# A change to a kernel

A Trainium2 kernel in raw Bass for eight cores. Each change is traced through the code before it is run; then its result is given, and at the end why.

## The inputs

The reference program's inputs, by name, type and shape, before any split over the cores:

~~~text
x: float32 [2, 1024, 256]
cond_1024: float32 [2, 256]
L0_cond_wi: float32 [256, 256]
L0_cond_ni: float32 [256]
L0_cond_wf: float32 [256, 256]
L0_cond_nf: float32 [256]
L0_cond_wg: float32 [256, 256]
L0_cond_ng: float32 [256]
L0_cond_wo: float32 [256, 256]
L0_cond_no_: float32 [256]
L0_cond_gn: float32 [256]
L0_cond_wm1: float32 [2048, 256]
L0_cond_nm1: float32 [256]
L0_cond_wm2: float32 [256, 1024]
L0_cond_nm2: float32 [1024]
L0_cond_wa0: float32 [256, 256]
L0_cond_na0: float32 [256]
L0_cond_wa1: float32 [1792, 256]
L0_cond_na1: float32 [256]
L0_cond_wa2: float32 [256, 896]
L0_cond_na2: float32 [896]
L0_cond_wa3: float32 [1536, 256]
L0_cond_ba3: float32 [1536]
L0_cond_na3: float32 [256]
L0_cond_wr: float32 [1536]
L0_cond_wa4: float32 [1536, 1536]
L0_cond_ba4: float32 [1536]
L0_cond_na4: float32 [1536]
L1_cond_Wqkv: float32 [256, 768]
L1_cond_bqkv: float32 [768]
L1_cond_Wproj: float32 [256, 256]
L1_cond_bproj: float32 [256]
L1_cond_W1: float32 [256, 1024]
L1_cond_b1: float32 [1024]
L1_cond_W2: float32 [1024, 256]
L1_cond_b2: float32 [256]
L1_cond_Wt: float32 [256, 1536]
L1_cond_bt: float32 [1536]
L1_cond_g1: float32 [256]
L1_cond_be1: float32 [256]
L1_cond_g2: float32 [256]
L1_cond_be2: float32 [256]
L2_cond_g1: float32 [256]
L2_cond_w_ada1: float32 [512, 256]
L2_cond_b_ada1: float32 [512]
L2_cond_w_qkv: float32 [768, 256]
L2_cond_b_qkv: float32 [768]
L2_cond_w_proj: float32 [256, 256]
L2_cond_b_proj: float32 [256]
L2_cond_g2: float32 [256]
L2_cond_w_ada2: float32 [512, 256]
L2_cond_b_ada2: float32 [512]
L2_cond_w_fc1: float32 [1024, 256]
L2_cond_b_fc1: float32 [1024]
L2_cond_w_fc2: float32 [256, 1024]
L2_cond_b_fc2: float32 [256]
L3_cond_norm1_w: float32 [256]
L3_cond_film1_w: float32 [256, 512]
L3_cond_film1_b: float32 [512]
L3_cond_q_w: float32 [256, 256]
L3_cond_q_b: float32 [256]
L3_cond_k_w: float32 [256, 256]
L3_cond_k_b: float32 [256]
L3_cond_v_w: float32 [256, 256]
L3_cond_v_b: float32 [256]
L3_cond_proj_w: float32 [256, 256]
L3_cond_proj_b: float32 [256]
L3_cond_norm2_w: float32 [256]
L3_cond_film2_w: float32 [256, 512]
L3_cond_film2_b: float32 [512]
L3_cond_mlp_w1: float32 [256, 1024]
L3_cond_mlp_b1: float32 [1024]
L3_cond_mlp_w2: float32 [1024, 256]
L3_cond_mlp_b2: float32 [256]
~~~

## The kernel

This version passes the check below. Parts that the changes do not touch are left out, as marked.

~~~python
from contextlib import ExitStack
import numpy as np
import concourse.bass as bass
from concourse import mybir
F32 = mybir.dt.float32
BF16 = mybir.dt.bfloat16
ACT = mybir.ActivationFunctionType
ALU = mybir.AluOpType
AX = mybir.AxisListType
NCORES, BATCHES = 8, 2
GROUP = NCORES // BATCHES
P = 128
B, L, D = 1, 1024, 256
T = B * L // P
CT = 4
CH = T // CT
CW = CT * P
# ... lines 18 to 23 left out
H, HD = 16, 16
HG = 4
NG = B * H // HG
OUT6 = 6 * D
ADA_H = 64 * ((int(D * 4.0 * 2 / 3) + 255) // 64)
BANK = 512
MAGIC = 1.5 * 2.0 ** 23
def ranges(items):
    at, out = 0, {}
# ... lines 33 to 40 left out
W0, W0_COLS = ranges([("wi", KD * D), ("wf", KD * D), ("wg", KD * D), ("wo", KD * D),
                      ("up", KD * 2 * HID), ("down", KH * D)])
WL, WL_COLS = ranges([("qkv", KD * 3 * D), ("proj", KD * D), ("up", KD * HID), ("down", KH * D)])
VECS, VEC_LEN = ranges([
# ... lines 45 to 53 left out
LAYER_ROWS = [("L0_ni", "L0_nm2"), ("L1_vb", "L1_vb"), ("L2_vb", "L2_b_fc1"), ("L3_v_b", "L3_mlp_b2")]
# ... lines 55 to 62 left out
PMAX = 8
ROW_LOADS = 16 * (B + 1)
STACKS = 3
# ... lines 66 to 71 stand in the diff
WIDE_AT = 2 * KD * L + 2 * T * D
AHEAD_AT = RAW_AT - CT * (D + 24)
FIRST_WEIGHTED_AT = 3 * T * D
class Count:
    def __init__(self, sem):
        self.sem, self.base = sem, 0
    def upto(self, n):
        return self.sem, self.base + n
class Counts:
# ... lines 81 to 87 left out
    def close(self, **reached):
        for n, k in reached.items():
            self._all[n].base += k
class Chain:
    def __init__(self, count):
        self.sem, self.n = count.sem, 0
    def mark(self, ins):
        ins.then_inc(self.sem, 1)
        self.n += 1
    def settle(self, eng):
        eng.wait_ge(self.sem, self.n)
    def link(self, eng, ins):
        self.mark(ins)
        self.settle(eng)
class Memory:
    pass
def keep_warm(nc, m, bank, n):
    for _ in range(n):
        nc.tensor.transpose(m.ps[:, bank * BANK:bank * BANK + P], m.ident[:, :], m.ident[:, :])
def load_table(nc, m, act, function):
    m.act_chain.link(act, nc.scalar.activation(m.first_act[:, :], m.ones[:, 0:1], function))
def over_tiles(row, tiles=CT):
    return row.unsqueeze(1).to_broadcast([row.shape[0], tiles, row.shape[-1]])
class Arena:
    def __init__(self, whole):
        self.whole, self.at = whole, 0
    def f32(self, *shape):
        return self._take(shape, F32)
    def bf16(self, *shape):
        return self._take(shape, BF16)
    def _take(self, shape, dt):
# ... lines 119 to 127 left out
        if len(shape) > 1:
            names = " ".join(f"d{i}" for i in range(len(shape)))
            ap = ap.rearrange(f"p ({names}) -> p {names}", **{f"d{i}": s for i, s in enumerate(shape)})
        return ap
def condition(nc, m, S, io):
    c_in, c_later_in, na0_in, small_in, x_in, flags_in, rows_in = S("c_in", "c_later_in", "na0_in", "small_in", "x_in", "flags_in", "rows_in")
    ident_ready, ones_ready, row_step, cols_ready, c_quant, c_turned = S(
# ... lines 135 to 147 stand in the diff
    w_small = a.f32(n_small)
    w_big = a.f32(ADA["wa4"][1])
# ... lines 150 to 164 left out
    spare = [m.w[:, n_small:n_small + piece], m.w[:, W0["wo"][0]:W0["wo"][0] + piece], m.w[:, W0["wo"][0] + piece:W0["wo"][0] + 2 * piece]]
# ... lines 166 to 175 left out
        at, n = VECS[name]
        return io["vecs"][at:at + n].partition_broadcast(B)
    def part(name):
        at, n = ADA[name]
# ... lines 180 to 208 left out
    with nc.Block() as block:
        @block.sync
        def _(sp):
            sp.dma_start(row_a[0:B, 0:D], io["c"]).then_inc(c_in.sem, 16)
            sp.dma_start(na0, vec("L0_na0")).then_inc(na0_in.sem, 16)
            def small_weight(i):
                at, n = ADA[SMALL[i]]
                sp.dma_start(w_small[:, at:at + n], io["ada_w"][:, at:at + n]).then_inc(small_w_in[i].sem, 16)
# ... lines 217 to 225 left out
            for i in range(pieces):
                if i == 0:
                    sp.dma_start(m.X[:, :, :], io["x"].rearrange("b (t p) d -> p (b t) d", p=P)).then_inc(x_in.sem, 16)
                at = n_small + i * piece
                if i < LAST:
                    sp.dma_start(big[i], io["ada_w"][:, at:at + piece]).then_inc(wa4_in[i].sem, 16)
                    continue
# ... lines 233 to 247 stand in the diff
            sp.wait_ge(*flags_in.upto(16))
        @block.gpsimd
        def _(pool):
# ... lines 251 to 267 left out
            pool.wait_ge(*bias_in.upto(16))
            scale_bias = halves(ba4)[:, :, 1, :]
            pool.tensor_scalar(scale_bias, scale_bias, 1.0, None, ALU.add).then_inc(shift_ready.sem, 1)
        @block.scalar
        def _(act):
            def weight_sum(i):
                w, t = part(SMALL[i])
                act.wait_ge(*small_w_in[i].upto(16))
                nc.scalar.activation(t, w, ACT.Abs, accum_out=absums[:, i:i + 1]).then_inc(absum.sem, 1)
            def small_signs(i):
                w, t = part(SMALL[i])
                act.wait_ge(*shifted.upto(i + 1))
                nc.scalar.activation(t, w, ACT.Sign, bias=m.unshift[:, :]).then_inc(ternary.sem, 1)
            def big_sum(at, arrived, j, cols):
                act.wait_ge(*arrived.upto(16))
                act.wait_ge(*absum.upto(len(SMALL) + at))
                nc.scalar.activation(junk_big[:, 0:cols.stop - cols.start], big[j][:, cols], ACT.Abs,
                                     accum_out=absums[:, 8 + at:9 + at]).then_inc(absum.sem, 1)
            def big_signs(i):
                act.wait_ge(*shifted.upto(len(SMALL) + i + 1))
                if i == 0:
                    act.wait_ge(*row_step.upto(STEPS["wa3", "product"] + 1))
                if i >= 3:
                    act.wait_ge(*ternary.upto(len(SMALL) + i - 2))
                nc.scalar.activation(big_t[i], big[i], ACT.Sign, bias=m.unshift[:, :]).then_inc(ternary.sem, 1)
            def squares(tag):
                k, src, tmp = ADA_IN_OUT[tag][0], INS[tag], OUTS[tag]
                begin(act, tag, "squares")
                nc.scalar.activation(tmp[0:B, 0:k], src[0:B, 0:k], ACT.Square, accum_out=st[0:B, 0:1]).then_inc(row_step.sem, 1)
# ... lines 297 to 321 left out
            big_sum(1, wa4_in[1], 1, slice(0, piece))
# ... lines 323 to 325 left out
            big_sum(2, wa4_in[2], 2, slice(0, piece))
            ints("wa3")
            act.wait_ge(*c_turned.upto(1))
            nc.scalar.activation(m.cond_ints, m.ps[:, C_TURN:C_TURN + KD], ACT.Copy, bias=-MAGIC).then_inc(cols_ready.sem, 1)
            big_sum(3, wa4_in[3], 3, slice(0, piece))
# ... lines 331 to 336 stand in the diff
                act.wait_ge(*w_shifted.upto(i + 1))
                nc.scalar.activation(w, raw, ACT.Sign, bias=m.unshift[:, :])
        @block.tensor
        def _(pe):
            pe.wait_ge(*ones_ready.upto(3))
            pe.wait_ge(*ident_ready.upto(2))
            def sums(cols, lo, hi, done):
                nc.tensor.matmul(m.ps[:, SUMS:SUMS + hi - lo], m.ones[:, :], cols[:, lo:hi], start=True, stop=True).then_inc(done.sem, 1)
# ... lines 345 to 349 left out
            def product(tag):
                k_in, n_out = ADA_IN_OUT[tag]
                begin(pe, tag, "product")
                kb = k_in // P
                pe.wait_ge(*ternary.upto(WIDX[tag] + 1))
                for c0 in range(0, n_out, BANK):
                    for k in range(kb):
                        cw_ = min(BANK, n_out - c0)
                        w = part(tag)[1][:, k * n_out + c0:k * n_out + c0 + cw_]
                        mm = nc.tensor.matmul(m.ps[0:B, c0:c0 + cw_], xT_u[:, k, :], w, start=(k == 0), stop=(k == kb - 1))
                mm.then_inc(row_step.sem, 1)
            def columns_product(tag):
                k_in, n_out = ADA_IN_OUT[tag]
                begin(pe, tag, "product")
                pe.wait_ge(*ternary.upto(WIDX[tag] + 1))
# ... lines 365 to 382 left out
            def params_product():
                begin(pe, "wa4", "product")
                last_ks = (2 * LAST, 2 * LAST + 1)
                for i in range(LAST):
# ... lines 387 to 389 left out
                    if i == LAST - 1:
                        pe.wait_ge(*w_absum.upto(len(W0_GATES)))
                        nc.tensor.matmul(m.ps[:, W_SUMS:W_SUMS + len(W0_GATES)], m.ones[:, :], w_absums[:, 0:len(W0_GATES)],
                                         start=True, stop=True).then_inc(w_sums_mm.sem, 1)
                        pe.wait_ge(*sides.upto(2))
                        piece_product([minus[:, n:n + 1] for n in range(2)], below)
                    pe.wait_ge(*ternary.upto(len(SMALL) + i + 1))
                    mm = piece_product([xT_u[:, k, 0:1] for k in (2 * i, 2 * i + 1)], big_t[i], first=(i == 0), last=(i == LAST - 1))
                mm.then_inc(row_step.sem, 1)
            pe.wait_ge(*absum.upto(1))
# ... lines 400 to 402 left out
            pe.wait_ge(*absum.upto(2))
# ... lines 404 to 407 left out
            pe.wait_ge(*absum.upto(4))
# ... lines 409 to 419 left out
            pe.wait_ge(*absum.upto(len(SMALL) + pieces + 1))
            pe.wait_ge(*dve_absum.upto(1))
# ... lines 422 to 425 left out
        def _(dve):
            mark, settle, link = dve_chain.mark, lambda: dve_chain.settle(dve), lambda i: dve_chain.link(dve, i)
            def weight_scales(lo, hi):
                dve.wait_ge(*scales_mm.upto({0: 1, 1: 2, 2: 3}[lo]))
                for i in range(lo, hi):
                    k, n = ADA_IN_OUT[SMALL[i]]
                    mark(nc.vector.tensor_scalar(wmean[:, i:i + 1], m.ps[:, SUMS + i - lo:SUMS + i - lo + 1],
                                                 1.0 / (k * n), 1e-5, ALU.mult, ALU.max))
                settle()
                nc.vector.reciprocal(wscale[:, lo:hi], wmean[:, lo:hi]).then_inc(scales.sem, 1)
            def small_shift(i):
                w, _ = part(SMALL[i])
                dve.wait_ge(*scales.upto(min(i + 1, 3)))
                nc.vector.tensor_scalar(w, w, wscale[:, i:i + 1], MAGIC, ALU.mult, ALU.add).then_inc(shifted.sem, 1)
# ... lines 440 to 445 stand in the diff
                x = INS[tag][0:B, 0:k_in]
                begin(dve, tag, "mean")
# ... lines 448 to 452 left out
                nc.vector.tensor_reduce(st[0:B, 3:4], x, AX.X, ALU.max, apply_absolute_value=True).then_inc(row_step.sem, 1)
# ... lines 454 to 475 left out
            def weighted_columns():
# ... lines 477 to 485 left out
                nc.vector.tensor_reduce(cst[:, 0:2], col_tmp, AX.X, ALU.add).then_inc(row_step.sem, 1)
# ... lines 487 to 574 left out
            nc.vector.tensor_reduce(absums[:, 8 + pieces + 1:8 + N_SUMS], big[LAST][:, dve_tail], AX.X, ALU.add,
                                    apply_absolute_value=True).then_inc(dve_absum.sem, 1)
# ... lines 577 to 592 left out
            settle()
    S.close(rows_in=16, w_absum=len(W0_GATES), w_sums_mm=1, w_shifted=len(W0_GATES))
class RestWeights:
# ... lines 596 to 603 stand in the diff
        self.parts = [(i, at) for i, name in enumerate(W0_REST) for at in range(0, W0[name][1], self.SUM_COLS)]
        assert list(W0)[3:] == list(W0_REST)
    def raw(self, name):
# ... lines 607 to 620 stand in the diff
        mm.then_inc(self.sums_mm.sem, 1)
    def weight_scales(self, dve, bank):
        ch, mean = self.m.dve_chain, self.m.wmean
        dve.wait_ge(*self.sums_mm.upto(1))
        for i, name in enumerate(W0_REST):
            ch.mark(self.nc.vector.tensor_scalar(mean[:, 3 + i:4 + i], self.m.ps[:, bank + i:bank + i + 1], 1.0 / (P * W0[name][1]), 1e-5,
                                                 ALU.mult, ALU.max))
        ch.settle(dve)
# ... lines 629 to 636 stand in the diff
    def shift_near(self, act):
        act.wait_ge(*self.scales.upto(1))
        for name, part, of in self.NEAR:
            i, w = W0_REST.index(name), self.raw(name)[:, self.piece(name, part, of)]
            self.nc.scalar.activation(w, w, ACT.Copy, scale=self.scale[:, i:i + 1], bias=MAGIC).then_inc(self.shifted.sem, 1)
    def shift_far(self, pool):
        pool.wait_ge(*self.scales.upto(1))
        for name, part, of in self.FAR:
            i, w = W0_REST.index(name), self.raw(name)[:, self.piece(name, part, of)]
            pool.tensor_scalar(w, w, self.scale[:, i:i + 1], MAGIC, ALU.mult, ALU.add).then_inc(self.shifted_far.sem, 1)
    def signs(self, act, name, part, of):
        if (name, part, of) in self.NEAR:
            act.wait_ge(*self.shifted.upto(self.NEAR.index((name, part, of)) + 1))
        else:
            act.wait_ge(*self.shifted_far.upto(self.FAR.index((name, part, of)) + 1))
        piece = self.piece(name, part, of)
        at = W0[name][0]
# ... lines 654 to 660 stand in the diff
        self.nc, self.m, self.io = nc, m, io
        self.sv = a.f32(VEC_LEN - SMALL_FIRST)[0:B, :]
        assert a.at <= AHEAD_AT
        self.cw = a.f32(COND_COLS)
        two = lambda ap: ap.rearrange("b (i d) -> b i d", i=2)
        at = B * PMAX * D
        self.shift_1, self.scale_1 = (two(m.prow[0:B, at + i * 2 * D:at + (i + 1) * 2 * D]) for i in range(2))
        self.small = a.f32(16)
        spare = m.w[:, W0_COLS:]
# ... lines 670 to 674 left out
        at, n = COND[name]
        cols = n // KD
# ... lines 677 to 689 left out
        at, n = COND[f"ada{i + 1}"]
        return self.cw[:, at:at + n], self.ada_t[:, i * n:(i + 1) * n]
    def magnitudes(self, act):
        act.wait_ge(*self.w_in.upto(16))
        for i in range(2):
            w = self.ada(i)[0]
            self.nc.scalar.activation(self.junk, w, ACT.Abs, accum_out=self.small[:, i:i + 1]).then_inc(self.absum.sem, 1)
            act.wait_ge(*self.absum.upto(i + 1))
    def sums(self, pe, bank):
        pe.wait_ge(*self.absum.upto(2))
        self.nc.tensor.matmul(self.m.ps[:, bank:bank + 2], self.m.ones[:, :], self.small[:, 0:2], start=True, stop=True).then_inc(self.sums_mm.sem, 1)
    def weight_scales(self, dve, bank):
# ... lines 702 to 705 left out
        self.nc.vector.reciprocal(self.small[:, 4:6], self.small[:, 2:4]).then_inc(self.scales.sem, 1)
# ... lines 707 to 717 left out
    def product(self, pe, j, bank):
        name, block = self.PARTS[j]
        if name == "Wt":
            x, cols = self.m.cond_cols[:, 1, :], slice(block * BANK, (block + 1) * BANK)
        else:
            x, cols = self.m.cond_cols[:, 0, :], slice(0, BANK)
        if name.startswith("ada"):
            pe.wait_ge(*self.ternary.upto(int(name[-1])))
            x = self.m.cond_ints
        out = self.m.ps[0:B, bank:bank + BANK]
        if not name.startswith("ada"):
            if j == 0:
                pe.wait_ge(*self.v_in.upto(16))
            bias = self.v("L1_bt" if name == "Wt" else f"L3_{name}_b")[:, block * BANK:(block + 1) * BANK]
            self.nc.tensor.matmul(out, self.m.ones[0:1, 0:B], bias, start=True, stop=False)
        for k in range(KD):
            mm = self.nc.tensor.matmul(out, x[:, k:k + 1], self.weight(name, k)[:, cols],
                                       start=(k == 0 and name.startswith("ada")), stop=(k == KD - 1))
        mm.then_inc(self.mm.sem, 1)
# ... lines 737 to 746 left out
    def read_row(self, act, j, bank):
        name = self.PARTS[j][0]
        act.wait_ge(*self.mm.upto(j + 1))
        scale = self.small[0:B, 5 + int(name[-1]):6 + int(name[-1])] if name.startswith("ada") else 1.0
        for h, (to, plus) in enumerate(self.targets(j)):
# ... lines 752 to 754 left out
        at, size = VECS[name]
# ... lines 756 to 759 left out
        mark, link = self.m.pool_chain.mark, lambda ins: self.m.pool_chain.link(pool, ins)
# ... lines 761 to 777 left out
    def done(self, pool):
        self.m.pool_chain.settle(pool)
        pool.memset(self.small[0:B, 15:16], 0.0).then_inc(self.step.sem, 1)
    def close(self, S):
        S.close(params_out=16)
# ... lines 783 to 786 left out
    at, n = PARAMS[f"L{layer}"]
# ... lines 788 to 790 left out
def load_weight_rows(sp, m, io, layer, rows_in):
    lo = VECS[LAYER_ROWS[layer][0]][0]
    hi = sum(VECS[LAYER_ROWS[layer][1]])
    sp.dma_start(m.srow[:, 0:hi - lo], io["vecs"][lo:hi].partition_broadcast(P)).then_inc(rows_in.sem, 16)
def raw_weights(m):
    return m.arena[:, RAW_AT:RAW_AT + WL_COLS]
def load_next_layer(sp, m, io, S, layer):
    film_in, = S("film_in")
    at = PARAMS[f"L{layer}"][0]
# ... lines 800 to 802 left out
    raw, raw_in = raw_weights(m), S(*(f"next_in_{n}" for n in WL))
    for name, done in zip(WL, raw_in):
        at, n = WL[name]
        sp.dma_start(raw[:, at:at + n], io[f"w{layer}"][:, at:at + n]).then_inc(done.sem, 16)
def hgrn_gates(nc, m, S, g, io):
    var_ready, rstd_ready, film_ready, weighted, quant_ready, turned, ints_ready, gates_mm, gates_read = S(
        "var_ready", "rstd_ready", "film_ready", "weighted", "quant_ready", "turned", "ints_ready", "gates_mm", "gates_read")
    a = Arena(m.arena)
    g.i, g.f, g.g = a.f32(T, D), a.f32(T, D), a.f32(T, D)
    u_of, mx = a.f32(2, 3, CT, D), a.f32(2, CT, D)
    ints = a.bf16(2, 3, KD, CW)
    bn, mv, ve, rstd = a.f32(2, CT, 6), a.f32(2, CT, 2), a.f32(2, CT), a.f32(2, CT)
    am, rec, cq = a.f32(2, 3, CT), a.f32(2, 3, CT), a.f32(2, 3, CT)
    dq, omf = a.f32(CH, 3, CT), a.f32(2, CT, D)
# ... lines 817 to 834 stand in the diff
    norm = [m.srow[:, w * D:(w + 1) * D] for w in range(3)]
    with nc.Block() as block:
        @block.sync
        def _(sp):
            later.load(sp)
        @block.vector
        def _(dve):
            mark, settle, link = ch.mark, lambda: ch.settle(dve), lambda i: ch.link(dve, i)
            for c in range(CH):
# ... lines 844 to 857 left out
                for t in tiles:
                    mark(nc.vector.bn_stats(bn[:, p, t, :], mx[:, p, t, :]))
                settle()
                for t in tiles:
                    mark(nc.vector.bn_aggr(mv[:, p, t, :], bn[:, p, t, :]))
                settle()
# ... lines 864 to 882 stand in the diff
                link(nc.vector.tensor_tensor(am[:, p, :, :], am[:, p, :, :], r3, ALU.mult))
                link(nc.vector.tensor_scalar(am[:, p, :, :], am[:, p, :, :], 1e-5, None, ALU.max))
                link(nc.vector.reciprocal(rec[:, p, :, :], am[:, p, :, :]))
                for w in range(3):
                    mark(nc.vector.tensor_scalar(dq[:, c, w, :], am[:, p, w, :], m.wmean[:, w:w + 1], None, ALU.mult))
# ... lines 888 to 895 left out
            later.weight_scales(dve, REST_SUMS)
            for c in range(CH):
# ... lines 898 to 923 stand in the diff
        def _(pe):
            def turn(c):
# ... lines 926 to 937 left out
            def gates(c):
                p = c % 2
                pe.wait_ge(*ints_ready.upto(6 * (c + 1)))
                if c:
                    pe.wait_ge(*gates_read.upto(3 * CT * c))
                    pe.wait_ge(*later.scales.upto(1))
# ... lines 944 to 950 left out
            def later_rows(js):
                for j in js:
# ... lines 953 to 968 stand in the diff
            def integers(c):
                for n in range(6):
# ... lines 971 to 973 left out
                    bank = fill_bank(("rows", 6 * c + n))
                    nc.scalar.activation(ints[:, c % 2, n // 2, n % 2, :], m.ps[:, bank:bank + CW], ACT.Copy,
                                         bias=-MAGIC).then_inc(ints_ready.sem, 1)
            def later_reads(js):
                for j in js:
# ... lines 979 to 988 stand in the diff
                    for t in range(CT):
                        act.wait_ge(*gates_mm.upto(CT * c + (t if w < 2 else t // 2 * 2 + 1) + 1))
                        at = t * BANK + w * D if w < 2 else CT * BANK + t * D
                        nc.scalar.activation(out[:, c * CT + t, :], m.ps[:, at:at + D], func,
# ... lines 993 to 1001 stand in the diff
    return later
def hgrn_scan(nc, m, S, g, later):
# ... lines 1004 to 1008 left out
    a.at = 3 * T * D
# ... lines 1010 to 1014 left out
    a.at = RAW_AT
    att = a.f32(2, CT, D)
    bn, mv, ve, rstd = a.f32(2, CT, 6), a.f32(2, CT, 2), a.f32(2, CT), a.f32(2, CT)
    am, rec, cq, dq = a.f32(2, CT), a.f32(2, CT), a.f32(2, CT), a.f32(2, CT)
# ... lines 1019 to 1022 left out
    wo = m.w[:, at_wo:at_wo + KD * D].rearrange("p (k n) -> p k n", k=KD)
# ... lines 1024 to 1164 left out
    S.close(chan_mm=4 * CH, chan_ready=4 * CH, scanned=KD * CH, back_mm=CH, normed=CH, var_ready=2 * CH,
            rstd_ready=2 * CH, quant_ready=CH, turned=2 * CH, ints_ready=2 * CH, out_mm=T, out_ready=T - CT, added=CH - 1)
    later.close(S)
def turn_chunk(nc, m, pe, src, c, rows_there, turned, read, tiles=CT):
# ... lines 1169 to 1189 left out
        at = 2 * BANK + t * D
# ... lines 1191 to 1194 left out
def rows_read(nc, m, act, att, c, out_mm, out_ready, added, dq=None):
    if c >= 2:
        act.wait_ge(*added.upto(c - 1))
    for t in range(CT):
        act.wait_ge(*out_mm.upto(CT * c + t // 2 * 2 + 2))
        at = 2 * BANK + t * D
        scale = 1.0 if dq is None else dq[:, c % 2, t:t + 1]
# ... lines 1202 to 1205 left out
    at = VECS[{2: "L2_b_proj", 3: "L3_proj_b"}[layer]][0] - VECS[LAYER_ROWS[layer][0]][0]
# ... lines 1207 to 1236 left out
def ternary_mlp(nc, m, S, io, layer):
# ... lines 1238 to 1245 left out
        at, n = table[name]
# ... lines 1247 to 1253 left out
        at = VECS["L2_vb"][0]
# ... lines 1255 to 1265 left out
    am, rec, cq = a.f32(2, CT), a.f32(2, CT), a.f32(2, CT)
# ... lines 1267 to 1271 left out
    film_ready, row_ss, weighted, rstd2_ready, hid_scale = S("film_ready", "row_ss", "weighted", "rstd2_ready", "hid_scale")
# ... lines 1273 to 1285 left out
    w_high, raw_in, biased = S("w_high", "next_in_qkv", "biased")
# ... lines 1287 to 1291 left out
    with nc.Block() as block:
# ... lines 1293 to 1296 left out
        def _(dve):
# ... lines 1298 to 1312 left out
            def row_film(c):
# ... lines 1314 to 1319 left out
                scale, shift = m.param(b, scale_row), m.param(b, shift_row)
# ... lines 1321 to 1355 left out
            def hidden_row(i):
                c, t, p = i // CT, i % CT, i % 2
                scale = dq[:, c % 2, t:t + 1]
# ... lines 1359 to 1636 left out
    S.close(w_high=1, next_in_qkv=16, hid_scale=T, film_ready=CH - 1, row_ss=CT * n_norm, weighted=CH - 1, rstd2_ready=n_norm, var_ready=CH - 1, rstd_ready=CH - 1, quant_ready=CH - 1, turned=2 * CH,
            ints_ready=2 * CH + 2 * T, up_mm=n_up * T,
            gate_ready=T, hid_ready=T if gated else 0, hid_var=T if gated else 0, hid_rstd=T if gated else 0,
            hid_normed=T if gated else 0, hid_quant=T, hid_turned=2 * T, out_mm=T, out_ready=T, added=pool_rows, pre_ready=0 if gated else T,
            biased=0 if gated else CH)
# ... lines 1642 to 1648 left out
    S.close(stored=16)
def dense_rows(nc, m, dve, ch, c, p, hf, bn, mv, ve, rstd, var_ready, rstd_there, eps, scale, shift, centred, x=None):
# ... lines 1651 to 1654 left out
    mark, settle, link = ch.mark, lambda: ch.settle(dve), lambda i: ch.link(dve, i)
# ... lines 1656 to 1692 left out
        a.at = AHEAD_AT
        self.rows, self.dq = a.f32(1, CT, D), a.f32(2, CT)
        self.bn, self.mv = a.f32(1, CT, 6), a.f32(1, CT, 2)
        self.ve, self.rstd, self.am, self.rec, self.cq, self.ss, self.rstd2 = (a.f32(1, CT) for _ in range(7))
# ... lines 1697 to 1753 left out
        link = lambda i: ch.link(dve, i)
        am, rec, cq, rstd2 = self.am[:, 0, :], self.rec[:, 0, :], self.cq[:, 0, :], self.rstd2[:, 0, :]
        dve.wait_ge(*self.weighted_ready.upto(1))
        link(nc.vector.tensor_reduce(am, self.weighted, AX.X, ALU.max, apply_absolute_value=True))
# ... lines 1758 to 1776 left out
    def close(self, S):
        S.close(**{f"{self.kind}_{n}": 1 for n in ("var", "rstd", "ready")})
        if self.layer == 0:
            S.close(**{f"{self.kind}_{n}": 1 for n in ("weighted", "rstd2", "quant")}, **{f"{self.kind}_squares": CT})
# ... lines 1781 to 1796 left out
        at, n = WL[name]
# ... lines 1798 to 1814 left out
    a.at = T * D
    qf = a.f32(4, CW)
    a.at = 2 * T * D + STACK_WORDS
# ... lines 1818 to 1823 left out
    am, rec, cq = a.f32(2, CT), a.f32(2, CT), a.f32(2, CT)
# ... lines 1825 to 1830 left out
    at, n = WL["qkv"]
# ... lines 1832 to 1839 left out
                sp.dma_start(m.cols[:, :], io["cols"]).then_inc(cols_in.sem, 16)
# ... lines 1841 to 2025 left out
    S.close(var_ready=CH - 1, rstd_ready=CH - 1, film_ready=CH - 1, turned=2 * CH, high_ready=2 * CH, low_ready=2 * CH if dense else 0, qk_mm=4 * CH,
            qk_high=4 * CH, qk_low=4 * CH, v_mm=2 * CH, v_ready=T, dq_mm=0 if dense else CH, dq_ready=0 if dense else CH,
            scaled=0 if dense else 4 * CH, qk_out0=32 * CH, qk_out1=32 * CH, cols_in=16 if layer == 1 else 0,
            rows_in=ROW_LOADS, film_in=16 * B)
# ... lines 2030 to 2055 left out
        a.at = 2 * T * D
# ... lines 2057 to 2060 left out
        self.io = io
    def load(self, sp, i):
        b, hg, _ = place(2 * i)
        cols = slice(b * L, (b + 1) * L)
# ... lines 2065 to 2067 left out
        cols = slice(c * HALF, (c + 1) * HALF)
        self._keys(sp, 0, place(0)[1], cols, cols, self.first_in)
    def load_first_queries(self, sp, c):
        cols = slice(c * HALF, (c + 1) * HALF)
        self._queries(sp, 0, place(0)[1], cols, cols, self.arrived[0] if c else self.first_in)
    def _rows(self, half, blk, hg, odd, cols):
        rows = self.io["qk"][half, blk + hg // 2, 64 * (hg % 2):64 * (hg % 2) + 64, cols]
# ... lines 2075 to 2088 left out
def attention(nc, m, S, io, layer):
# ... lines 2090 to 2114 left out
    scale = HD ** -0.5
# ... lines 2116 to 2129 left out
    done, last_turn = 0, steps
    for step in fills:
        upto = min(FIRST_UNITS + STEP_UNITS * (step + 1) + AHEAD_UNITS, units)
# ... lines 2133 to 2141 left out
        done = max(done, upto)
# ... lines 2143 to 2162 left out
    with nc.Block() as block:
# ... lines 2164 to 2208 left out
        def _(pe):
# ... lines 2210 to 2296 left out
            tiles, pair = list(early), 0
            for what in FIRST_FILLS:
# ... lines 2299 to 2301 left out
                else:
                    x = tiles.pop(0)
# ... lines 2304 to 2310 stand in the diff
                    warm_halves(*(HALF,) * WARM_TURN)
                fill(x)
# ... lines 2313 to 2334 left out
        def _(dve):
            def tile_max(x):
# ... lines 2337 to 2342 left out
                if h == 0:
                    dve.wait_ge(*pair_read.upto(u // 2 + 1))
                    more = above[:, u // 2, u % 2, :]
                    nc.vector.tensor_tensor_reduce(more, m.ps[:, bank:bank + BANK], more, 1.0, LOWEST, ALU.add, ALU.max,
                                                   accum_out=maxes[:, 0, col, 0:1]).then_inc(maxed.sem, 1)
                    return
                nc.vector.tensor_reduce(maxes[:, h % 2, col, half:half + 1], m.ps[:, bank:bank + BANK], AX.X, ALU.max).then_inc(maxed.sem, 1)
# ... lines 2350 to 2353 left out
            def negate(h):
# ... lines 2355 to 2357 left out
                nc.vector.tensor_reduce(neg[:, h % 2, :], maxes[:, h % 2, :, :] if h else maxes[:, 0, :, 0:1], AX.X, ALU.max, negate=True).then_inc(neg_ready.sem, 1)
# ... lines 2359 to 2434 left out
    loads = [len([i for i in range(NG) if i % STACKS == s]) for s in range(STACKS)]
    S.close(s_mm=units, maxed=units, pair_mm=FIRST_PAIRS, pair_read=FIRST_PAIRS, negated=1, neg_ready=NH, max_turned=NH, max_read=NH, st_mm=2 * steps,
            exped=2 * steps, pv_mm=steps, ot_ready=NH, o_turned=NH, normed=NH, v_copied=NG, preset=2, ones_set=2,
            row_in0=rows_of(NH - 2), row_in1=rows_of(NH - 1), w_high=len(high_pieces),
            **{f"next_in_{n}": 16 for n in LATER if layer == 1},
            first_in=16 * 3 * LOADS // 2, **{f"stack_in{s}": loaded(s, n) for s, n in enumerate(loads)})
def quantize_outputs(nc, m, dve, c):
    mark, link = m.dve_chain.mark, lambda i: m.dve_chain.link(dve, i)
    o, u = m.o[:, c * CT:(c + 1) * CT, :], m.v[:, c * CT:(c + 1) * CT, :]
    am, scale, dq = (m.out_scales[:, i, c, :] for i in range(3))
    link(nc.vector.tensor_reduce(am, o, AX.X, ALU.max, apply_absolute_value=True))
# ... lines 2446 to 2453 left out
def projection(nc, m, S, layer):
# ... lines 2455 to 2457 left out
    at, n = WL["proj"]
    w = [m.w[:, h * WL_COLS + at:h * WL_COLS + at + n].rearrange("p (k n) -> p k n", k=KD) for h in range(2 if dense else 1)]
    a = Arena(m.arena)
    a.at = 2 * T * D
    high, low, product = a.bf16(2, KD, CW), a.bf16(2, KD, CW), a.f32(T, D)
# ... lines 2463 to 2466 left out
    with nc.Block() as block:
# ... lines 2468 to 2516 left out
        def _(act):
# ... lines 2518 to 2526 left out
            for t in range(0 if dense else CT, 0 if dense else T):
                act.wait_ge(*out_mm.upto(t // 2 * 2 + 2))
                at = out_bank(t // CT, t % CT)
                done = nc.scalar.activation(product[:, t, :], m.ps[:, at:at + D], ACT.Copy,
                                            scale=m.out_scales[:, 2, t // CT, t % CT:t % CT + 1])
# ... lines 2532 to 2565 left out
    S.close(turned=2 * CH, high_ready=2 * CH, low_ready=2 * CH if dense else 0, quant_ready=0 if dense else CH - AHEAD, out_mm=T, scaled_out=(T if dense else T - CT) // 2)
def dense_mlp(nc, m, S, io, layer):
# ... lines 2568 to 2580 left out
        at, n = WL[name]
# ... lines 2582 to 2586 left out
        eps, rows, gate, bias = 1e-5, (4, 5), 6, lambda b: m.param(b, 7)
    else:
        at = VECS["L3_mlp_b2"][0] - VECS[LAYER_ROWS[3][0]][0]
        eps, rows, gate, bias = 1e-6, (2, 3), None, lambda b: m.srow[:, at:at + D]
    UP_BANKS, OUT_BANKS = 3, (3, 4, 6, 7)
    prepares = layer == 1
    w_absum, w_sums_mm, w_scales, w_scaled = S("w_absum", "w_sums_mm", "w_scales", "w_shifted")
    raw, raw_in = raw_weights(m), S(*(f"next_in_{n}" for n in WL))
# ... lines 2595 to 2598 left out
    with nc.Block() as block:
# ... lines 2600 to 2694 left out
        def _(pe):
            def turn(c):
                turn_chunk(nc, m, pe, hf[:, c % 2] if c else first.rows[:, 0], c, first.of(c, film_ready), turned, low_ready)
            def up(c):
# ... lines 2699 to 2707 left out
            def down(c):
# ... lines 2709 to 2729 left out
        def _(act):
# ... lines 2731 to 2744 left out
            def weight_sums(which):
                for i in which:
# ... lines 2747 to 2749 left out
                    nc.scalar.activation(junk[:, 0:raw_parts[i].shape[1]], raw_parts[i], ACT.Abs,
                                         accum_out=absums[:, i:i + 1]).then_inc(w_absum.sem, 1)
# ... lines 2752 to 2765 left out
    S.close(var_ready=CH - 1, rstd_ready=CH - 1, film_ready=CH - 1, turned=2 * CH, high_ready=2 * CH, low_ready=2 * CH, up_mm=KH * CH,
            gelu_ready=KH * CH, hid_high=KH * CH, hid_low=KH * CH, out_mm=T, out_ready=T - CT, gated=CT, biased=CH)
    if prepares:
        S.close(w_absum=n_w, w_sums_mm=1, w_scales=1, w_shifted=n_w, **{f"next_in_{n}": 16 for n in WL})
def wide_rows(nc, m, S, io):
# ... lines 2771 to 2780 left out
    a.at = WIDE_AT + OT * D
# ... lines 2782 to 2787 left out
    raw, raw_in = raw_weights(m), dict(zip(WL, S(*(f"next_in_{n}" for n in WL))))
    def part(name, h=0):
        at, n = WL[name]
        return m.w[:, h * WL_COLS + at:h * WL_COLS + at + n]
    def raw_part(name):
        at, n = WL[name]
# ... lines 2794 to 2930 left out
    S.close(var_ready=CH, rstd_ready=CH, film_ready=CH, turned=KD * n, high_ready=KD * n, low_ready=KD * n, qk_mm=KD * n,
            qk_high=KD * n, qk_low=KD * n, v_mm=2 * CH, v_ready=CT // 2 * CH, v_halved=CH - 1, rows_in=ROW_LOADS, film_in=16 * B, w_high=len(LATER),
            **{f"next_in_{n}": 16 for n in LATER})
def wide_attention(nc, m, S, layer):
# ... lines 2935 to 2945 left out
    scale = D ** -0.5
# ... lines 2947 to 3081 left out
def own_mlp(nc, m, S):
# ... lines 3083 to 3104 left out
    with nc.Block() as block:
# ... lines 3106 to 3118 left out
        def _(pool):
            pool.tensor_tensor(m.own, m.own, over_tiles(b2, OT), ALU.add).then_inc(biased.sem, 1)
# ... lines 3121 to 3132 left out
        def _(pe):
            def up(j):
# ... lines 3135 to 3139 left out
            def down(j):
# ... lines 3141 to 3157 left out
    S.close(turned=KD, high_ready=KD, low_ready=KD, up_mm=KH, gelu_ready=KH, hid_high=KH, hid_low=KH, out_mm=OT, biased=1)
def four_layers(nc, io):
    with ExitStack() as ctx:
        m = Memory()
        def sb(name, shape, dt=F32):
            return ctx.enter_context(nc.sbuf_tensor(name, shape, dt))
        m.X = sb("X", [P, T, D])
        m.own_flags = sb("own_flags", [P, GROUP])
# ... lines 3166 to 3171 stand in the diff
        m.film = sb("film", [P, B, 2, D])
        m.prow = sb("prow", [P, max(B * PMAX * D, 2 * OUT6 + 3 * D)])
        m.srow = sb("srow", [P, 6 * D + HID])
        m.cols = sb("cols", [P, COL_N])
        cond_cols, cond_ints, cond_max = sb("cond_cols", [P, 2 * KD]), sb("cond_ints", [P, KD], BF16), sb("cond_max", [B, 1])
        m.cond_cols = cond_cols[:, :].rearrange("p (i k) -> p i k", i=2)
        m.cond_ints, m.cond_max = cond_ints[:, :], cond_max[:, :]
        m.wmean = sb("wmean", [P, 8])
# ... lines 3180 to 3262 left out
~~~

## The check

Each version is built for the chip and then run in the instruction-level simulator with its race detector on. The run must end, and the outputs must be finite and agree with the reference within bounds. A version can fail by a data race, a semaphore race, a deadlock, NaN or inf, wrong values, a read of memory that it has not written, or a refusal by the build. The simulator fills memory that was never written with NaN and refuses most reads of bytes that still belong to an earlier tile.

## Change 1, to the kernel above

~~~diff
--- before.py
+++ after.py
@@ -66,6 +66,7 @@
 STACK_WORDS = STACKS * HG // 2 * L
 ARENA = 33600
 RAW_AT = ARENA - WL_COLS
+EARLY_PARTS = 2
 W0_GATES = ("wi", "wf", "wg")
 W0_REST = ("wo", "up", "down")
 W0_RAW = {"wo": 0, "up": KD * D, "wi": 9 * KD * D, "wf": 10 * KD * D, "wg": 11 * KD * D, "down": 3 * T * D}
@@ -135,13 +136,13 @@
         "ident_ready", "ones_ready", "row_step", "cols_ready", "c_quant", "c_turned")
     absum, scales_mm, scales, shifted, ternary, sides = S("absum", "scales_mm", "scales", "ada_shifted", "ternary", "sides")
     w_absum, w_sums_mm, w_shifted, x_var = S("w_absum", "w_sums_mm", "w_shifted", "x_var")
-    dve_absum, bias_in, shift_ready = S("dve_absum", "bias_in", "shift_ready")
+    dve_absum, bias_in, shift_ready, early_sums = S("dve_absum", "bias_in", "shift_ready", "early_sums")
     SMALL = ["wa0", "wa1", "wa2", "wa3"]
     piece = 2 * OUT6
     pieces = ADA["wa4"][1] // piece
     small_w_in = S(*(f"ada_in_{n}" for n in SMALL))
     wa4_in = S(*(f"wa4_in{j}" for j in range(pieces + 1)))
-    raw_in = dict(zip(W0, S(*(f"raw_in{i}" for i in range(len(W0))))))
+    raw_in = dict(zip([*W0, "up_rest"], S(*(f"raw_in{i}" for i in range(len(W0) + 1)))))
     dve_chain = m.dve_chain
     a = Arena(m.arena)
     n_small = ADA["wa4"][0]
@@ -233,15 +234,19 @@
                 sp.dma_start(big[i][:, 0:tail.start], io["ada_w"][:, at:at + tail.start]).then_inc(wa4_in[LAST].sem, 16)
                 sp.dma_start(big[i][:, tail], io["ada_w"][:, at + tail.start:at + piece]).then_inc(wa4_in[pieces].sem, 16)
             sp.wait_ge(*ternary.upto(len(SMALL)))
+            def raw_weight(name, lo, hi, done=None):
+                at = W0[name][0]
+                sp.dma_start(w_small[:, W0_RAW[name] + lo:W0_RAW[name] + hi],
+                             io["w0"][:, at + lo:at + hi]).then_inc(raw_in[done or name].sem, 16)
+            raw_weight("wo", 0, W0["wo"][1])
+            raw_weight("up", 0, W0["up"][1] // 2)
             for name in W0_GATES:
-                at, n = W0[name]
-                sp.dma_start(w_small[:, W0_RAW[name]:W0_RAW[name] + n], io["w0"][:, at:at + n]).then_inc(raw_in[name].sem, 16)
+                raw_weight(name, 0, W0[name][1])
             at, n = VECS["L0_ba4"]
             sp.dma_start(ba4, io["vecs"][at:at + n].partition_broadcast(P)).then_inc(bias_in.sem, 16)
             sp.dma_start(m.own_flags[:, :], io["own"]).then_inc(flags_in.sem, 16)
-            for name in W0_REST:
-                at, n = W0[name]
-                sp.dma_start(w_small[:, W0_RAW[name]:W0_RAW[name] + n], io["w0"][:, at:at + n]).then_inc(raw_in[name].sem, 16)
+            raw_weight("up", W0["up"][1] // 2, W0["up"][1], "up_rest")
+            raw_weight("down", 0, W0["down"][1])
             sp.wait_ge(*row_step.upto(STEPS["wa3", "squares"] + 1))
             load_weight_rows(sp, m, io, 0, rows_in)
             sp.wait_ge(*rows_in.upto(16))
@@ -331,6 +336,11 @@
             big_sum(4, wa4_in[4], 4, slice(0, piece))
             big_sum(5, wa4_in[LAST], LAST, slice(0, tail.start))
             big_sum(6, wa4_in[pieces], LAST, act_tail)
+            for n, (name, cols) in enumerate((("wo", W0["wo"][1]), ("up", W0["up"][1] // 2))):
+                act.wait_ge(*raw_in[name].upto(16))
+                nc.scalar.activation(spare[1][:, 0:cols], w_small[:, W0_RAW[name]:W0_RAW[name] + cols], ACT.Abs,
+                                     accum_out=m.rest_sums[:, n:n + 1]).then_inc(early_sums.sem, 1)
+                act.wait_ge(*early_sums.upto(n + 1))
             for i in range(LAST):
                 big_signs(i)
             for i, (raw, w) in enumerate(gate_w):
@@ -440,6 +450,7 @@
             def big_shift(i):
                 nc.vector.tensor_scalar(big[i], big[i], wscale[:, 4:5], MAGIC, ALU.mult, ALU.add).then_inc(shifted.sem, 1)
             def side(to, bound, compare):
+                dve.wait_ge(*early_sums.upto(EARLY_PARTS))
                 nc.vector.tensor_scalar(to, big[LAST], wscale[:, 4:5], bound, ALU.mult, compare).then_inc(sides.sem, 1)
             def before_product(tag):
                 k_in = ADA_IN_OUT[tag][0]
@@ -596,8 +607,8 @@
     SUM_COLS = 4 * KD * D
     def __init__(self, nc, m, S, a, junk):
         self.nc, self.m, self.junk = nc, m, junk
-        self.small, self.scale = a.f32(8), a.f32(4)
-        self.raw_in = dict(zip(W0, S(*(f"raw_in{i}" for i in range(len(W0))))))
+        self.small, self.scale = m.rest_sums, a.f32(4)
+        self.raw_in = dict(zip([*W0, "up_rest"], S(*(f"raw_in{i}" for i in range(len(W0) + 1)))))
         self.absum, self.sums_mm, self.scales, self.shifted, self.ternary = S(
             "w_absum", "w_sums_mm", "w_scales", "w_shifted", "rest_ternary")
         self.shifted_far, = S("w_shifted_far")
@@ -607,14 +618,14 @@
         at, n = W0_RAW[name], W0[name][1]
         return self.m.arena[:, at:at + n]
     def magnitudes(self, act):
-        for n, (i, at) in enumerate(self.parts):
-            act.wait_ge(*self.raw_in[W0_REST[i]].upto(16))
-            act.wait_ge(*self.absum.upto(n))
+        for n, (i, at) in list(enumerate(self.parts))[EARLY_PARTS:]:
+            act.wait_ge(*self.raw_in[W0_REST[i] if at == 0 else "up_rest"].upto(16))
+            act.wait_ge(*self.absum.upto(n - EARLY_PARTS))
             w = self.raw(W0_REST[i])
             w = w[:, at:min(at + self.SUM_COLS, w.shape[1])]
             self.nc.scalar.activation(self.junk[:, 0:w.shape[1]], w, ACT.Abs, accum_out=self.small[:, n:n + 1]).then_inc(self.absum.sem, 1)
     def sums(self, pe, bank):
-        pe.wait_ge(*self.absum.upto(len(self.parts)))
+        pe.wait_ge(*self.absum.upto(len(self.parts) - EARLY_PARTS))
         for n, (i, at) in enumerate(self.parts):
             mm = self.nc.tensor.matmul(self.m.ps[:, bank + i:bank + i + 1], self.m.ones[:, :], self.small[:, n:n + 1],
                                        start=(at == 0), stop=(n + 1 == len(self.parts) or self.parts[n + 1][1] == 0))
@@ -629,8 +640,8 @@
         self.nc.vector.reciprocal(self.scale[:, 0:3], mean[:, 3:6]).then_inc(self.scales.sem, 1)
         dve.wait_ge(*self.scales.upto(1))
         ch.mark(self.nc.vector.tensor_scalar(mean[:, 3:6], mean[:, 3:6], 1.0 / 127, None, ALU.mult))
-    NEAR = [("wo", 0, 1), ("up", 0, 2)]
-    FAR = [("up", 1, 2), ("down", 0, 1)]
+    NEAR = [("wo", 0, 1), ("up", 0, 1)]
+    FAR = [("down", 0, 1)]
     def piece(self, name, part, of):
         n = W0[name][1] // of
         return slice(part * n, (part + 1) * n)
@@ -654,7 +665,7 @@
         self.nc.scalar.activation(self.m.w[:, at + piece.start:at + piece.stop], self.raw(name)[:, piece], ACT.Sign,
                                   bias=self.m.unshift[:, :]).then_inc(self.ternary.sem, 1)
     def close(self, S):
-        S.close(w_absum=len(self.parts), w_sums_mm=1, w_scales=1, w_shifted=len(self.NEAR), w_shifted_far=len(self.FAR))
+        S.close(w_absum=len(self.parts) - EARLY_PARTS, w_sums_mm=1, w_scales=1, w_shifted=len(self.NEAR), w_shifted_far=len(self.FAR))
 class LaterParams:
     PARTS = [("Wt", 0), ("Wt", 1), ("Wt", 2), ("film1", 0), ("film2", 0), ("ada1", 0), ("ada2", 0)]
     def __init__(self, nc, m, S, io, a):
@@ -817,18 +828,25 @@
     rest = RestWeights(nc, m, S, a, ints[:, 1].rearrange("p w k n -> p (w k n)"))
     later = LaterParams(nc, m, S, io, a)
     ch = m.dve_chain
-    BESIDE = 2
+    BESIDE, BEFORE = 2, 4
     REST_SUMS = 5 * BANK
     FILLS = [("rows", n) for n in range(6)] + [("row", j) for j in range(BESIDE)]
-    FILLS += [("rows", n) for n in range(6, 12)] + [("row", j) for j in range(BESIDE, 7)]
+    FILLS += [("rows", n) for n in range(6, 12)] + [("row", j) for j in range(BEFORE, 7)]
     slot_of = {x: n for n, x in enumerate(FILLS)}
     def fill_bank(x):
+        if x[0] == "row" and BESIDE <= x[1] < BEFORE:
+            return (x[1] - BESIDE) * BANK
         return (6 + slot_of[x] % 2) * BANK
     def wait_free(eng, x):
         n = slot_of[x] - 2
         if n >= 0:
             what, j = FILLS[n]
             eng.wait_ge(*{"rows": ints_ready, "row": later.read}[what].upto(j + 1))
+    ORDER = [(0, 1, 2), (2, 0, 1)]
+    POOLED = [(1, 2), (2,)]
+    assert CH == len(ORDER)
+    def pooled_before(c):
+        return len([w for n in range(c) for w in POOLED[n]])
     def rows_of(c):
         return u_of[:, 1 - c % 2]
     w3 = m.w[:, 0:3 * KD * D].rearrange("p (w k n) -> p w k n", w=3, k=KD)
@@ -864,19 +882,18 @@
                 link(nc.vector.tensor_tensor(rec[:, p, 0, :], mv[:, p, :, 0], mv[:, p, :, 0], ALU.mult))
                 nc.vector.scalar_tensor_tensor(ve[:, p, :], rec[:, p, 0, :], 1e-8, mv[:, p, :, 1], ALU.add,
                                                ALU.add).then_inc(var_ready.sem, 1)
-                if c == 1:
-                    dve.wait_ge(*rest.ternary.upto(4))
                 if c >= 2:
                     dve.wait_ge(*turned.upto(6 * (c - 1)))
-                link(nc.vector.tensor_tensor(u[:, 0, :, :], mx[:, p, :, :], over_tiles(norm[0]), ALU.mult))
-                for w in range(3):
-                    if w == 2 and c == 0:
+                for w in ORDER[c]:
+                    if w in POOLED[c]:
+                        dve.wait_ge(*weighted.upto(pooled_before(c) + POOLED[c].index(w) + 1))
+                    else:
+                        if c == 1:
+                            dve.wait_ge(*rest.ternary.upto(3))
+                        link(nc.vector.tensor_tensor(u[:, w, :, :], mx[:, p, :, :], over_tiles(norm[w]), ALU.mult))
+                    mark(nc.vector.tensor_reduce(am[:, p, w, :], u[:, w, :, :], AX.X, ALU.max, apply_absolute_value=True))
+                    if w == 0 and c == 0:
                         rest.weight_scales(dve, REST_SUMS)
-                    if w == 2 and c:
-                        link(nc.vector.tensor_tensor(u[:, 2, :, :], mx[:, p, :, :], over_tiles(norm[2]), ALU.mult))
-                    elif w:
-                        dve.wait_ge(*weighted.upto(2 * c + w))
-                    mark(nc.vector.tensor_reduce(am[:, p, w, :], u[:, w, :, :], AX.X, ALU.max, apply_absolute_value=True))
                 settle()
                 dve.wait_ge(*rstd_ready.upto(c + 1))
                 r3 = over_tiles(rstd[:, p, :], 3)
@@ -898,26 +915,26 @@
                 if c == CH - 1:
                     later.to_ternary(dve)
                 tiles = slice(c * CT, (c + 1) * CT)
-                dve.wait_ge(*gates_read.upto(3 * CT * (c + 1)))
+                dve.wait_ge(*gates_read.upto(3 * CT * c + (CT if c else 3 * CT)))
                 link(nc.vector.tensor_scalar(omf[:, c % 2, :, :], g.f[:, tiles, :], -1.0, 1.0, ALU.mult, ALU.add))
+                dve.wait_ge(*gates_read.upto(3 * CT * c + (2 * CT if c else 3 * CT)))
                 mark(nc.vector.tensor_tensor(g.i[:, tiles, :], g.i[:, tiles, :], omf[:, c % 2, :, :], ALU.mult))
                 settle()
         @block.gpsimd
         def _(pool):
             def weigh(c, w):
                 pool.wait_ge(*film_ready.upto(c + 1))
-                if c == 1:
-                    pool.wait_ge(*rest.ternary.upto(4))
                 if c >= 2:
                     pool.wait_ge(*turned.upto(6 * (c - 1)))
                 pool.tensor_tensor(rows_of(c)[:, w, :, :], mx[:, c % 2, :, :], over_tiles(norm[w]), ALU.mult).then_inc(weighted.sem, 1)
             for c in range(CH):
                 p = c % 2
-                weigh(c, 1)
+                weigh(c, POOLED[c][0])
                 pool.wait_ge(*var_ready.upto(c + 1))
                 pool.tensor_tensor(rstd[:, p, :], ve[:, p, :], m.neghalf[:, 0:CT], ALU.pow).then_inc(rstd_ready.sem, 1)
+                for w in POOLED[c][1:]:
+                    weigh(c, w)
                 if c == 0:
-                    weigh(c, 2)
                     rest.shift_far(pool)
             later.scaling(pool)
         @block.tensor
@@ -953,16 +970,20 @@
                     wait_free(pe, ("row", j))
                     later.product(pe, j, fill_bank(("row", j)))
             rest.sums(pe, REST_SUMS)
+            keep_warm(nc, m, 4, 20)
             turn(0)
             pe.wait_ge(*rest.scales.upto(1))
             gates(0)
             pe.wait_ge(*later.w_in.upto(16))
             later_rows(range(BESIDE))
             pe.wait_ge(*gates_read.upto(3 * CT))
+            for j in range(BESIDE, BEFORE):
+                later.product(pe, j, fill_bank(("row", j)))
             later.sums(pe, REST_SUMS)
             turn(1)
+            pe.wait_ge(*later.read.upto(BEFORE))
             gates(1)
-            later_rows(range(BESIDE, 7))
+            later_rows(range(BEFORE, 7))
         @block.scalar
         def _(act):
             load_table(nc, m, act, ACT.Abs)
@@ -979,10 +1000,10 @@
                     later.read_row(act, j, fill_bank(("row", j)))
             rest.magnitudes(act)
             rest.shift_near(act)
-            for piece in rest.NEAR + rest.FAR[0:1]:
+            for piece in rest.NEAR:
                 rest.signs(act, *piece)
             integers(0)
-            rest.signs(act, *rest.FAR[1])
+            rest.signs(act, *rest.FAR[0])
             gate_order = [(0, ACT.Silu, g.i), (2, ACT.Silu, g.g), (1, ACT.Sigmoid, g.f)]
             for c in range(CH):
                 for w, func, out in gate_order if c % 2 == 0 else gate_order[2:] + gate_order[0:2]:
@@ -993,9 +1014,9 @@
                                              scale=dq[:, c, w, t:t + 1]).then_inc(gates_read.sem, 1)
                 if c + 1 < CH:
                     later.magnitudes(act)
-                    later_reads(range(BESIDE))
+                    later_reads(range(BEFORE))
                     integers(c + 1)
-            later_reads(range(BESIDE, 7))
+            later_reads(range(BEFORE, 7))
     S.close(var_ready=CH, rstd_ready=CH, quant_ready=3 * CH, turned=6 * CH, ints_ready=6 * CH, gates_mm=T,
             gates_read=3 * T, film_ready=CH, weighted=CH + 1)
     rest.close(S)
@@ -2304,7 +2325,7 @@
                     fill(x)
                     if pair == FIRST_PAIRS:
                         warm_halves(HALF, HALF // 2)
-                    elif x[1] % 2 == 0:
+                    else:
                         warm_half(0, PV_BANK, HALF)
             for x in tiles:
                 if x[0] == "turn":
@@ -3166,6 +3187,7 @@
         m.ident = sb("ident", [P, P])
         m.ones = sb("ones", [P, P])
         m.first_act = sb("first_act", [P, 1])
+        m.rest_sums = sb("rest_sums", [P, 4])
         m.neghalf = sb("neghalf", [P, 32])
         m.unshift = sb("unshift", [P, 1])
         m.w = sb("w", [P, 2 * WL_COLS], BF16)
~~~

### Trace

1. Hunks in order.
- `EARLY_PARTS = 2`, and in `condition` a semaphore `early_sums` and a seventh `raw_in` under the key `up_rest`.
- SP loads `wo` and the first half of `up` before the gates, and the rest of `up` and `down` after the flags.
- ACT sums `wo` and half of `up` into `m.rest_sums`, with scratch in `spare[1]`. DVE's `side` waits for `early_sums`.
- `RestWeights`: `small` becomes `m.rest_sums`, the counts drop by two, and `NEAR`/`FAR` are regrouped.
- `hgrn_gates`: `FILLS`, banks 0 and 1 for rows 2 and 3, `ORDER`, `POOLED`, DVE waits on `weighted`, `rest.ternary` and `gates_read`, a dropped pool wait, `keep_warm` on bank 4, and a new split of `later_reads`.
- `attention`: `warm_half` on every such turn.
- A new SBUF tensor `rest_sums`, [P, 4].

2. Sizes. KD = 2, so KD*D = 512. `W0_RAW` puts `up` at 512 and `wi` at 4608, which fits `up` = 4096 columns, HID = 1024 and KH = 8. Then `wo` = 512 and `down` = 2048, at 6144..8192. With `SUM_COLS` = 2048 the parts are (wo,0), (up,0), (up,2048), (down,0): four columns, as many as `rest_sums` has. The early ACT loop covers exactly parts 0 and 1. In `magnitudes`, part 2 has at = 2048 and waits for `up_rest`; part 3 has at = 0 and waits for `down`. All four columns are written before `rest.sums` reads them.

3. Semaphores of this move. `raw_in["up"]` and `raw_in["up_rest"]` each receive one DMA's 16, so neither wait can be met by the other's engines. Both dictionaries map the same names to `raw_in0..6`. `w_absum` now gets increments for n = 2 and 3, with waits upto(0) and upto(1); PE waits for 4 - 2 = 2, and close adds 2. `w_shifted` closes at 2 and `w_shifted_far` at 1, matching the lists. `early_sums` rises to 2, each step awaited by ACT itself.

4. Does the earlier DMA overwrite a small weight? `sp.wait_ge(*ternary.upto(len(SMALL)))` still stands before every raw load, and no wait between the loads was crossed. Queue order was never the guard, and the loads go to disjoint columns.

5. Does the scratch in `spare[1]` overwrite something live? It is `m.w` from column 1536 to 4608, and the new writes reach 1536 + 2048 = 3584. If the ternary small weights lie in `m.w` at their `ADA` offsets (the body of `part` is left out), `wa1` may be there. The act stream has passed `ints("wa3")`, whose input is the result of the `wa2` product. The product possibly still running is `wa3`. It ends at `n_small`, which must be at least 8192 to hold raw `down` in `w_small`. For 256 inputs and 1536 outputs it takes 3072 columns, so it starts at 5120 or later. No overlap appears on that layout. The `ADA` table itself is left out.

6. Who else writes the spare columns? `side` writes `to`, which may be there; it gained `dve.wait_ge(*early_sums.upto(EARLY_PARTS))`. `big_signs` is on ACT after the sums; the Trainium skill calls ACT's queue strict FIFO, and ACT waited for each sum's completion.

7. Deadlock there? ACT's early sums need SP's loads, which need `ternary` at 4. All of ACT's printed work from `big_sum(4)` to `big_signs(0)` contains no `small_signs`, so those come earlier. DVE's `side` needs only ACT's sums, which need no `side`. No cycle.

8. Dropped pool wait. The arena has g.i, g.f, g.g at 0..6144 and `u_of` from 6144. Chunk 1 uses `u_of[:, 0]`: w = 0 at 6144..7168, w = 1 at 7168..8192, w = 2 at 8192..9216. Raw `down` ends at 8192. Pool's only chunk-1 write to `u_of` is w = 2 (`POOLED[1] = (2,)`), outside the raw weights. DVE writes w = 0 and 1 after `rest.ternary.upto(3)`, and there are three signs: wo, up, down. The dropped wait is not needed.

9. `weighted` by hand. Pool: c = 0 gives w = 1 (count 1) and w = 2 (count 2); c = 1 gives w = 2 (count 3). DVE: c = 0 waits 1 and 2; c = 1 has `pooled_before(1)` = 2 and waits 3. Close is CH + 1 = 3. Pool's c = 1 `weigh` needs `film_ready` 2, which DVE raises before it waits for `weighted` 3 if it stands with the left-out film lines.

10. `rest.weight_scales` now runs after the w = 0 reduce. It waits for `sums_mm`, from PE's first instruction group, which waits only for ACT's magnitudes. Pool's `shift_far` then gets `scales`; its chunk-0 weighs came earlier. The `down` sign follows `integers(0)`, which needs chunk 0's quantisation, and DVE waits for three signs only in chunk 1. No cycle.

11. Full `up` in `shift_near`: ACT has waited for both loads, the first in `condition` and the second in `magnitudes`. The sign of `up` waits `shifted` 2. The raw columns 0..4608 are overwritten by gate outputs only later on ACT.

12. Banks. Slots: rows 0..5 at 0..5, row 0,1 at 6,7, rows 6..11 at 8..13, row 4,5,6 at 14..16. Rows 6 and 7 wait for `later.read` 1 and 2; rows 8 waits `ints_ready` 7; row 4 waits `ints_ready` 11; row 6 waits `later.read` 5. Rows 2 and 3 take banks 0 and 1 after `gates_read` 12, when chunk 0's gates are all read. `gates(1)` rewrites them after `later.read.upto(BEFORE)`, that is 4. ACT reads rows 0..3 after the magnitudes, needing `mm` 4, which PE reaches without anything further from ACT. `later.sums` writes bank 5, freed by the same `gates_read` 12.

13. `keep_warm` writes bank 4, columns 0..127, fp32 identity both ways. DVE reads `rest.sums` in bank 5, fills are in 6 and 7, and the next writer of bank 4 is PE itself in `gates(0)`. No PSUM collision.

14. `gates_read` on DVE. For c = 1, ACT's order is f, i, g: 12 + 4 covers g.f before `omf`, and 12 + 8 covers g.i before the product. For c = 0, both waits are 12. Right in both trips.

15. Do rows 2 and 3 land in memory still in use, now that they are read before chunk 1's integers? `targets` is left out, so this stays unsettled. Rows 0 and 1 were already read at that point. Neither is an `ada` row, so neither needs `later.scales`.

16. `warm_half(0, PV_BANK, HALF)` adds writes of the kind that even fills made at the same place. Its reader lines are left out; no printed line reads that bank in this phase.

17. Weighing. Every counted wait balances, and each moved buffer has an ordering line. The riskiest new access is the scratch in `spare[1]`, closed towards DVE by `dve.wait_ge(*early_sums.upto(EARLY_PARTS))` and towards PE by `ints("wa3")`. A data race through left-out targets or the `PV_BANK` reader is the remaining danger. The forecast is a pass.

Verdict before the run: it passes the check (chance of passing: 80 in 100).

### Result

The version passed the check. It also gave the right result on a Trainium2 chip.

## Why change 1 passed

A near version failed with a semaphore race:

~~~text
SemaphoreRace: Activation (I-172) waits for semaphore $146 raw_in4 >= 16, which can be met by SP (I-68) (incremented it to 16) and also by SP (I-74) (incremented it to 32): on hardware the wait may pass after either.
~~~

From that version to this one:

~~~diff
--- before.py
+++ after.py
@@ -143,5 +143,5 @@
     small_w_in = S(*(f"ada_in_{n}" for n in SMALL))
     wa4_in = S(*(f"wa4_in{j}" for j in range(pieces + 1)))
-    raw_in = dict(zip(W0, S(*(f"raw_in{i}" for i in range(len(W0))))))
+    raw_in = dict(zip([*W0, "up_rest"], S(*(f"raw_in{i}" for i in range(len(W0) + 1)))))
     dve_chain = m.dve_chain
     a = Arena(m.arena)
@@ -235,7 +235,8 @@
                 sp.dma_start(big[i][:, tail], io["ada_w"][:, at + tail.start:at + piece]).then_inc(wa4_in[pieces].sem, 16)
             sp.wait_ge(*ternary.upto(len(SMALL)))
-            def raw_weight(name, lo, hi):
+            def raw_weight(name, lo, hi, done=None):
                 at = W0[name][0]
-                sp.dma_start(w_small[:, W0_RAW[name] + lo:W0_RAW[name] + hi], io["w0"][:, at + lo:at + hi]).then_inc(raw_in[name].sem, 16)
+                sp.dma_start(w_small[:, W0_RAW[name] + lo:W0_RAW[name] + hi],
+                             io["w0"][:, at + lo:at + hi]).then_inc(raw_in[done or name].sem, 16)
             raw_weight("wo", 0, W0["wo"][1])
             raw_weight("up", 0, W0["up"][1] // 2)
@@ -245,5 +246,5 @@
             sp.dma_start(ba4, io["vecs"][at:at + n].partition_broadcast(P)).then_inc(bias_in.sem, 16)
             sp.dma_start(m.own_flags[:, :], io["own"]).then_inc(flags_in.sem, 16)
-            raw_weight("up", W0["up"][1] // 2, W0["up"][1])
+            raw_weight("up", W0["up"][1] // 2, W0["up"][1], "up_rest")
             raw_weight("down", 0, W0["down"][1])
             sp.wait_ge(*row_step.upto(STEPS["wa3", "squares"] + 1))
@@ -608,5 +609,5 @@
         self.nc, self.m, self.junk = nc, m, junk
         self.small, self.scale = m.rest_sums, a.f32(4)
-        self.raw_in = dict(zip(W0, S(*(f"raw_in{i}" for i in range(len(W0))))))
+        self.raw_in = dict(zip([*W0, "up_rest"], S(*(f"raw_in{i}" for i in range(len(W0) + 1)))))
         self.absum, self.sums_mm, self.scales, self.shifted, self.ternary = S(
             "w_absum", "w_sums_mm", "w_scales", "w_shifted", "rest_ternary")
@@ -617,10 +618,7 @@
         at, n = W0_RAW[name], W0[name][1]
         return self.m.arena[:, at:at + n]
-    @staticmethod
-    def loads(i):
-        return 16 * (2 if W0_REST[i] == "up" else 1)
     def magnitudes(self, act):
         for n, (i, at) in list(enumerate(self.parts))[EARLY_PARTS:]:
-            act.wait_ge(*self.raw_in[W0_REST[i]].upto(self.loads(i)))
+            act.wait_ge(*self.raw_in[W0_REST[i] if at == 0 else "up_rest"].upto(16))
             act.wait_ge(*self.absum.upto(n - EARLY_PARTS))
             w = self.raw(W0_REST[i])
~~~

The load of `up` is now split in two, and each half is consumed by a different wait. The second half has its own semaphore: `raw_weight("up", W0["up"][1] // 2, W0["up"][1], "up_rest")`, with `raw_in[done or name].sem` in the helper.

In the near version both halves raised `raw_in["up"]`. By the order of `W0` that is `raw_in4`, the semaphore in the message. ACT's early sum waits for 16, which I-68 or I-74 can supply. The message does not name the operands of I-68 and I-74, but SP raises that semaphore only in the two `raw_weight("up", ...)` calls, so they are the first-half and second-half loads. The code issues five DMAs between them, which fits the numbers 69 to 73.

The Trainium skill's DMA page states the rule. The 16 engines finish independently, and two DMAs in flight on one semaphore can fill a count between them. SP's issue order therefore does not say which half has landed. The near version's later wait, `self.loads(i)`, which is 32 for `up`, was the full total; the wait for 16 was the unsafe one.

Here the wait for 16 in `condition` sees `up` alone, and `magnitudes` waits with `W0_REST[i] if at == 0 else "up_rest"`. The old kernel was safe because it loaded `up` once and nothing else raised `raw_in4`. The near version on a chip: not run.

The trace in hindsight. The forecast was right. Step 3 decided it: two semaphores, so neither `up` wait can be met by the other load.

Step 7 says "`side` needs only ACT's sums"; it also reads `big[LAST]` and `wscale[:, 4:5]`. Step 11 says raw columns are "overwritten by gate outputs only later on ACT"; DVE also rewrites `g.i`, in columns 0 to 2048, behind `gates_read`.

Steps 5, 6, 15 and 16 rested partly on left-out lines: the `ADA` layout, `targets` and the `PV_BANK` reader. The pass closes those doubts for the simulator; the chip's right result shows one good run. Step 17 ranked the `spare[1]` scratch as riskiest, while the near version broke at the load that step 3 had closed. Step 17 also says the scratch is closed towards PE by `ints("wa3")`; by step 5 that covers the products up to `wa2`, and `wa3` rests on the layout alone.

To carry over. When one DMA load is split and an earlier consumer waits for the first part alone, check that each part raises its own semaphore, or that the later part is issued only after that wait or after the first part's full count; two loads in flight on one count let either satisfy the smaller wait.
